# A change to a kernel

A Trainium2 kernel in raw Bass. Each change is traced through the code before it is run; then its result is given, and at the end why.

## The inputs

The reference program's inputs, by name, type and shape:

~~~text
x: float32 [32, 64, 128]
ctx_1024: float32 [32, 64, 128]
fside_BxSx3_0: float32 [32, 64, 3]
L0_attn_gain: float32 []
L0_attn_w_q: float32 [128, 128]
L0_attn_w_k: float32 [128, 128]
L0_attn_w_v: float32 [128, 128]
L0_attn_w_o: float32 [128, 128]
L0_xattn_Wq: float32 [128, 128]
L0_xattn_bq: float32 [128]
L0_xattn_Wk: float32 [128, 128]
L0_xattn_bk: float32 [128]
L0_xattn_Wv: float32 [128, 128]
L0_xattn_bv: float32 [128]
L0_xattn_Wo: float32 [128, 128]
L0_xattn_bo: float32 [128]
L0_ffn_w_gate: int32 [384, 128]
L0_ffn_w_up: int32 [384, 128]
L0_ffn_w_down: int32 [128, 384]
L1_attn_w_q: float32 [128, 128]
L1_attn_s_q: float32 []
L1_attn_b_q: float32 [128]
L1_attn_w_k: float32 [128, 128]
L1_attn_s_k: float32 []
L1_attn_b_k: float32 [128]
L1_attn_w_v: float32 [128, 128]
L1_attn_s_v: float32 []
L1_attn_b_v: float32 [128]
L1_attn_w_o: float32 [128, 128]
L1_attn_s_o: float32 []
L1_attn_b_o: float32 [128]
L1_xattn_Wq: float32 [128, 128]
L1_xattn_bq: float32 [128]
L1_xattn_Wk: float32 [128, 128]
L1_xattn_bk: float32 [128]
L1_xattn_Wv: float32 [128, 128]
L1_xattn_bv: float32 [128]
L1_xattn_Wo: float32 [128, 128]
L1_xattn_bo: float32 [128]
L1_xattn_P: float32 [16, 16]
L1_ffn_w_gate: float32 [384, 128]
L1_ffn_w_up: float32 [384, 128]
L1_ffn_w_down: float32 [128, 384]
L2_attn_w_attn: float32 [128, 384]
L2_attn_w_proj: float32 [128, 128]
L2_xattn_ln_m_g: float32 [128]
L2_xattn_ln_m_b: float32 [128]
L2_xattn_ln_l_g: float32 [128]
L2_xattn_ln_l_b: float32 [128]
L2_xattn_Wq: float32 [128, 1024]
L2_xattn_Wkv: float32 [128, 2048]
L2_xattn_Wout: float32 [1024, 128]
L2_ffn_base_w: float32 [128, 128]
L2_ffn_base_b: float32 [128]
L2_ffn_lora_A: float32 [8, 128, 16]
L2_ffn_lora_B: float32 [8, 16, 128]
L2_ffn_router_w: float32 [8, 128]
L2_ffn_router_b: float32 [8]
L3_attn_Wq: float32 [128, 128]
L3_attn_Wk: float32 [128, 128]
L3_attn_Wv: float32 [128, 128]
L3_attn_conv_q: float32 [128, 4]
L3_attn_conv_k: float32 [128, 4]
L3_attn_conv_v: float32 [128, 4]
L3_attn_Wb: float32 [128, 4]
L3_attn_fir_s: float32 [128, 3]
L3_attn_fir_m: float32 [128, 15]
L3_attn_fir_l: float32 [128, 64]
L3_attn_gW1: float32 [2688, 256]
L3_attn_gb1: float32 [256]
L3_attn_gW2: float32 [256, 20]
L3_attn_gb2: float32 [20]
L3_attn_log_tau: float32 [4]
L3_attn_eps_logit: float32 [4, 5]
L3_attn_norm_w: float32 [32]
L3_attn_Wo: float32 [128, 128]
L3_xattn_Wq: float32 [128, 128]
L3_xattn_bq: float32 [128]
L3_xattn_Wk: float32 [128, 128]
L3_xattn_bk: float32 [128]
L3_xattn_Wv: float32 [128, 128]
L3_xattn_bv: float32 [128]
L3_xattn_Wo: float32 [128, 128]
L3_xattn_bo: float32 [128]
L3_ffn_router_w: float32 [128, 8]
L3_ffn_w1: float32 [8, 128, 128]
L3_ffn_w2: float32 [8, 128, 128]
L3_ffn_shared_gate_up: float32 [128, 256]
L3_ffn_shared_down: float32 [128, 128]
L3_ffn_shared_gate_w: float32 [128, 1]
~~~

## The kernel

This version passes the check below. Parts that the changes do not touch are left out, as marked.

~~~python
from contextlib import ExitStack
import numpy as np
import concourse.bass as bass
from concourse import mybir
ALU = mybir.AluOpType
ACT = mybir.ActivationFunctionType
AX = mybir.AxisListType.X
F32 = mybir.dt.float32
I32 = mybir.dt.int32
P = 128
SEQ = 64
B = 32
NTOK = B * SEQ
NT = NTOK // P
NS = 2
TS = 2
ST = TS * P
SQ = ST // SEQ
NITER = NT // (NS * TS)
H, HD = 16, 8
GR = 4
V9 = HD + 1
H2, D2 = 16, 64
KV2 = 2 * SEQ
HID = 384
NE = 8
RND = 1.5 * 2.0 ** 23
ARENA = 8704
LATENCY = 80.0
PERIODS = np.geomspace(0.01, 1.0, 4).astype(np.float32)
INV_FREQ = (2.0 * np.pi / PERIODS).astype(np.float32)
PI_A, PI_B = 6.28125, 0.0019340515136718750
PI_C = float(2 * np.pi - PI_A - PI_B)
def constants():
    i = np.arange(P)[:, None]
    j = np.arange(P)[None, :]
    c = {}
    c["ident"] = (i == j)
    c["fold"] = (i % SEQ == np.arange(SEQ)[None, :])
    c["causal"] = (i % SEQ <= j % SEQ)
    c["within"] = (i // SEQ == j // SEQ) & (i <= j)
    for m in (1, 2, 4, 8, 16, 32):
        c[f"up{m}"] = (i // (2 * m) == j // (2 * m)) & ((j // m) % 2 == 1) & ((i // m) % 2 == 0)
    c["blocks"] = (i // 32 == j // 32)
    c["ident32"] = (i % 32 == np.arange(32)[None, :])
    c["head_bias"] = np.where(i // HD == j // HD, 0.0, -1e30)
    c["parity"] = ((i // HD) % 2 == np.arange(2)[None, :])
    c["pair"] = ((i // (2 * HD)) % 2 == np.arange(2)[None, :])
    c["headsel"] = (i // 32 == np.arange(4)[None, :])
    d = np.arange(P) % HD
    rows = np.arange(8)[:, None]
    c["sin_sel"] = np.pad(np.where(rows == d % 4, np.where(d < 4, -1.0, 1.0), 0.0), ((0, P - 8), (0, 0)))
    c["cos_sel"] = np.pad((rows - 4 == d % 4) * 1.0, ((0, P - 8), (0, 0)))
    k = np.arange(156)[None, :]
    c["statsel"] = (k - 76 == i // 32)
    e = np.arange(NE)
    c["before"] = np.broadcast_to((e[None, :] < e[:, None]).reshape(1, NE * NE), (P, NE * NE))
    c["half_neg"] = np.full((P, 8), -0.5)
# ... lines 59 to 61 left out
    c["one_row"] = np.ones((P, P))
    return {n: np.ascontiguousarray(a, dtype=np.float32) for n, a in c.items()}
def offsets(widths):
    at, n = {}, 0
    for name, w in widths:
        at[name] = (n, w)
        n += w
    return at, n
CONST_W = [(n, a.shape[1]) for n, a in constants().items()]
A_W = [("L0a_gain", 1)] + [(f"L0x_{n}", w) for n, w in (("Wq", P), ("Wk", P), ("Wv", P), ("Wo", P), ("bq", 1),
       ("bk", 1), ("bv", 1), ("bo", P))] + \
      [(f"L1a_{n}", w) for n, w in (("Wq", P), ("Wk", P), ("Wv", P), ("Wo", P), ("bq", 1), ("bk", 1), ("bv", 1),
       ("bo", P), ("sq", 1), ("sk", 1), ("sv", 1), ("so", 1))] + \
      [(f"L1x_{n}", w) for n, w in (("Wq", P), ("Wk", P), ("Wv", P), ("Wo", P), ("bq", 1), ("bk", 1), ("bv", 1),
       ("bo", P), ("P", H))]
RAW_W = [("L0a_w", 4 * P), ("L1f_w", 9 * P)]
C_W = [("L2a_w", 3 * P), ("L2a_Wo", P), ("L2x_mg", 1), ("L2x_mb", 1), ("L2x_lg", 1), ("L2x_lb", 1),
# ... lines 79 to 82 left out
       ("L3x_Wq", P), ("L3x_Wk", P), ("L3x_Wv", P), ("L3x_Wo", P), ("L3x_bq", 1), ("L3x_bk", 1), ("L3x_bv", 1),
       ("L3x_bo", P), ("L3x_Wqp", P), ("L3x_Wkp", P), ("L3x_bqp", 1), ("L3x_bkp", 1),
       ("L3f_in", NE + 1), ("L3f_w1", NE * P), ("L3f_w2", NE * P), ("L3f_gu", 2 * P), ("L3f_down", P)]
NSTAT = 20 * 256
CONST, NCONST = offsets(CONST_W)
AW, NAW = offsets(A_W)
RAW, NRAW = offsets(RAW_W)
CW, NCW = offsets(C_W)
class Step:
    def __init__(self, queue, lane, after, fn, a, k):
        self.queue, self.lane, self.after, self.fn, self.a, self.k = queue, lane, after, fn, a, k
        self.counted, self.token, self.end, self.rest = False, None, 0.0, 0.0
        self.cost = queue.cost(fn, a)
class Queue:
    def __init__(self, eng, sem, fixed, per_column):
        self.eng, self.sem, self.n, self.known = eng, sem, 0, {}
        self.fixed, self.per_column = fixed, per_column
        self.recorder, self.pending = None, []
    def cost(self, fn, a):
        columns = max(int(np.prod(t.shape[1:])) for t in a if isinstance(t, bass.AP))
        return self.fixed + self.per_column * columns
    def put(self, fn, *a, **k):
        if self.recorder is None:
            return fn(*a, **k)
        step = Step(self, self.recorder.lane, self.pending, fn, a, k)
        self.pending = []
        self.recorder.steps.append(step)
        return step
    def mark(self, ins):
        if isinstance(ins, Step):
            ins.counted = True
            return ins
        self.n += 1
        ins.then_inc(self.sem, 1)
        return self, self.n
    def wait(self, *tokens):
        for t in tokens:
            if t is None:
                continue
            if self.recorder is not None:
                self.pending.append(t)
                continue
            q, n = t
            if self.known.get(q, 0) < n:
                self.eng.wait_ge(q.sem, n)
                self.known[q] = n
    def do(self, after, fn, *a, **k):
        self.wait(*after)
        return self.mark(self.put(fn, *a, **k))
    def matmul(self, *a, **k):
        return self.put(self.eng.matmul, *a, **k)
    def transpose(self, *a, **k):
        return self.put(self.eng.transpose, *a, **k)
    def reset(self):
        self.n, self.known = 0, {}
class Recorder:
    def __init__(self, queues):
        self.queues, self.steps, self.lane = queues, [], None
    def record(self, lane, work, *args):
        outer, self.lane = self.lane, lane
        for q in self.queues:
            q.recorder = self
        work(*args)
        self.lane = outer
        if outer is None:
            for q in self.queues:
                assert not q.pending
                q.recorder = None
    def flush(self):
        lines = {}
        for step in self.steps:
            lines.setdefault((step.lane, step.queue), []).append(step)
        before = {}
        for line in lines.values():
            before.update(zip(line[1:], line))
        for step in reversed(self.steps):
            step.rest += step.cost
            for t in step.after:
                t.rest = max(t.rest, step.rest + LATENCY)
            if step in before:
                before[step].rest = max(before[step].rest, step.rest)
        free = {q: 0.0 for q in self.queues}
        heads = {key: 0 for key in lines}
        while heads:
            best = None
            for (lane, q), n in heads.items():
                step = lines[lane, q][n]
                if any(t.token is None for t in step.after):
                    continue
                start = max([free[q]] + [t.end + LATENCY for t in step.after])
                rank = (start, -step.rest)
                if best is None or rank < best[0]:
                    best = rank, (lane, q), step
            (start, _), (lane, q), step = best
            step.end = free[q] = start + step.cost
            q.recorder = None
            q.wait(*[t.token for t in step.after])
            ins = step.fn(*step.a, **step.k)
            if step.counted:
                step.token = q.mark(ins)
            heads[lane, q] += 1
            if heads[lane, q] == len(lines[lane, q]):
                del heads[lane, q]
        self.steps = []
def bc(ap, axis, n):
    u = ap.unsqueeze(axis)
    shape = list(u.shape)
    shape[axis] = n
    return u.to_broadcast(shape)
def decoder(nc, x, ctx_in, coords, const_d, aw_d, raw_d, intw_d, cw_d, stat_d, out):
    es = ExitStack()
    with es:
        def sb(name, shape, dt=F32):
            return es.enter_context(nc.sbuf_tensor(name, shape, dt))
        X = sb("X", [P, NT, P])
        CT = sb("CT", [P, NTOK])
        CN = sb("CN", [P, NTOK])
        ROT = sb("ROT", [P, 2, NTOK])
        XT = ROT[:, 0, :]
        CC = sb("CC", [P, NCONST])
        WA = sb("WA", [P, NAW])
        WC = sb("WC", [P, NCW])
        L0A = sb("L0A", [P, 4, P])
        L0F = sb("L0F", [P, 9, P])
        L1F = sb("L1F", [P, 9, P])
        G1S = sb("G1S", [P, 256])
        AR = sb("AR", [P, NS, ARENA])
        MASKS = sb("MASKS", [P, 24])
        SM = sb("SM", [P, 64])
        PR5 = sb("PR5", [P, 44])
        PS = [es.enter_context(nc.psum_tensor(f"PS{s}", [P, 4, 512], F32)) for s in range(NS)]
        sems = [es.enter_context(nc.semaphore(f"s_{n}")) for n in ("pe", "act", "dve", "pool")]
        s_load = es.enter_context(nc.semaphore("s_load"))
        s_late = es.enter_context(nc.semaphore("s_late"))
        s_raw = es.enter_context(nc.semaphore("s_raw"))
        s_out = es.enter_context(nc.semaphore("s_out"))
        engines = ((nc.tensor, 0.0, 1.7), (nc.scalar, 200.0, 0.72), (nc.vector, 65.0, 1.05), (nc.gpsimd, 100.0, 2.2))
        pe, act, dve, pool = queues = [Queue(e, s, *price) for (e, *price), s in zip(engines, sems)]
        V, A, G, T = nc.vector, nc.scalar, nc.gpsimd, pe
        def sync_all():
            nc.all_engine_barrier(sems_to_clear=range(sems[0].num, sems[-1].num + 1))
            for q in queues:
                q.reset()
        def drain_all():
            last = [(q, q.n) for q in queues if q.n]
            for q in queues:
                q.wait(*last)
            nc.sync.wait_ge(sems[2], dve.n)
            sync_all()
        recorder = Recorder(queues)
        def cc(name):
            o, w = CONST[name]
            return CC[:, o:o + w]
        def wa(name):
            o, w = AW[name]
            return WA[:, o:o + w]
        def wc(name):
            o, w = CW[name]
            return WC[:, o:o + w]
        ident = cc("ident")
        flat = AR[:, :, :].rearrange("p s n -> p (s n)")
        raw = flat[:, 0:NRAW]
# ... lines 245 to 287 left out
        V.wait_ge(s_load, 32)
        nc.tensor.wait_ge(s_load, 32)
        G.wait_ge(s_load, 32)
        for e in (A, V, nc.tensor, G):
# ... lines 292 to 307 left out
        for k, (src, ready, dst) in enumerate([(ctok, None, CT)] * 4 + [(cnt, b2, CN)] * 4):
# ... lines 309 to 366 left out
        def mask_columns(o, w, name, scaled):
            for k, (bias, scale, mask) in enumerate((("bq", "sq", "parity"), ("bk", "sk", "pair"))):
                for h in range(2):
                    mk = cc(mask)[:, h:h + 1]
                    if scaled:
                        dve.do([], V.tensor_tensor, MASKS[:, o + 4 * k + 2 * h:o + 4 * k + 2 * h + 1], mk,
                               w(f"{name}_{scale}"), ALU.mult)
                    else:
                        dve.do([], V.tensor_copy, MASKS[:, o + 4 * k + 2 * h:o + 4 * k + 2 * h + 1], mk)
                    dve.do([], V.tensor_tensor, MASKS[:, o + 4 * k + 2 * h + 1:o + 4 * k + 2 * h + 2], mk,
                           w(f"{name}_{bias}"), ALU.mult)
# ... lines 378 to 380 left out
        def norm(st, ready):
# ... lines 382 to 395 left out
            st.normed = act.do([m], A.copy, st.xt[:, :], st.ps[:, 0, 0:ST])
        def values(st, src, ready, weight, bank):
            pe.wait(ready)
            w4 = weight.rearrange("p (r g n) -> p r g n", r=GR, g=2)
# ... lines 400 to 409 left out
            return t
        def softmax(st, scored, width, E, AT, scale):
            ps, exps, copies = st.ps, [], []
            for r in range(GR):
                n = 512 // width
                sc3 = ps[:, r, :].rearrange("p (a k) -> p a k", k=width)
                er = E[:, 512 * r:512 * r + 512]
                mx = st.sc[:, 64 + 8 * r:64 + 8 * r + n]
                a = dve.do([scored[r]], V.tensor_reduce, mx, sc3, AX, ALU.max)
                a = dve.do([a], V.tensor_tensor, er.rearrange("p (a k) -> p a k", k=width), sc3, bc(mx, 2, width),
                           ALU.subtract)
                exps.append(act.do([a], A.activation, er, er, ACT.Exp, scale=scale))
            for r in range(GR):
                pe.wait(exps[r])
                for n in range(4):
                    m = T.transpose(ps[:, r, n * P:(n + 1) * P], E[:, (4 * r + n) * P:(4 * r + n + 1) * P], ident)
                m = pe.mark(m)
                on, fn = ((act, A.copy), (dve, V.tensor_copy))[r % 2]
                copies.append(on.do([m], fn, AT[:, 512 * r:512 * r + 512], ps[:, r, :]))
            return copies
        def rsqrt(y, x_, tmp, ready):
            yi, xi = y.bitcast(I32), x_.bitcast(I32)
            a = dve.do([ready], V.tensor_scalar, yi, xi, 1, None, ALU.logical_shift_right)
            a = dve.do([a], V.tensor_scalar, yi, yi, -1, 0x5f3759df, ALU.mult, ALU.add)
            for _ in range(3):
                a = dve.do([a], V.tensor_tensor, tmp, y, x_, ALU.mult)
                a = dve.do([a], V.scalar_tensor_tensor, tmp, tmp, -0.5, y, ALU.mult, ALU.mult)
                a = dve.do([a], V.scalar_tensor_tensor, y, tmp, 1.5, y, ALU.add, ALU.mult)
            return a
        def weigh(st, AT, ready, v_ready, eps):
            pe.wait(v_ready, ready[0], ready[1])
            for r in range(GR):
                pe.wait(ready[r])
                for q in range(SQ):
                    o = ((q % 2) * GR + r) * 4 * V9
                    m = T.matmul(st.ps[:, q // 2, o:o + 4 * V9], lhsT=AT[:, (r * SQ + q) * P:(r * SQ + q + 1) * P],
                                 rhs=st.v2[:, q * GR + r, :], start=True, stop=True)
            m = pe.mark(m)
            rec = st.sc[:, 256:320].rearrange("p (b n c) -> p b n c", b=2, c=4)
            for b in range(2):
                o5 = st.ps[:, b, 0:8 * 4 * V9].rearrange("p (n c k) -> p n c k", c=4, k=V9)
                if eps:
                    a = dve.do([m], V.tensor_scalar, rec[:, b, :, :], o5[:, :, :, HD], eps, None, ALU.add)
                    a = dve.do([a], V.reciprocal, rec[:, b, :, :], rec[:, b, :, :])
                else:
                    a = dve.do([m], V.reciprocal, rec[:, b, :, :], o5[:, :, :, HD])
            for b in range(2):
                for h in range(2):
                    rows = slice(64 * h, 64 * h + 64)
                    o5 = st.ps[rows, b, 0:8 * 4 * V9].rearrange("p (n h g k) -> p n h g k", h=2, g=2, k=V9)
                    dst = st.on[rows, :, :].rearrange("p q (r g h d) -> p (q r) g h d", r=GR, g=2, h=2)
                    r4 = rec[rows, b, :, :].rearrange("p n (h g) -> p n h g", h=2)[:, :, h, :]
                    a = dve.do([a], V.tensor_tensor, dst[:, 8 * b:8 * b + 8, :, h, :], o5[:, :, h, :, 0:HD],
                               bc(r4, 3, HD), ALU.mult)
            st.weighed = a
# ... lines 465 to 483 left out
        def attention(st, name, w, src, masks=None, mix=None, rope=None, scale_v=1.0, scale_o=1.0):
# ... lines 485 to 495 left out
            E, AT = ar[:, 4096:6144], ar[:, 6144:8192]
            if mix is None:
                qm = ar[:, 0:2 * ST].rearrange("p (q h t) -> p q h t", q=SQ, h=2)
                km = ar[:, 2 * ST:4 * ST].rearrange("p (q h t) -> p q h t", q=SQ, h=2)
                if rope:
                    cs, r = rope
                    rq = ar[:, 4 * ST:8 * ST].rearrange("p (c n t) -> p c n t", c=2, n=2)
                    for c, biases in enumerate((("bq", "bk"), ("bqp", "bkp"))):
                        for k, bias in enumerate(biases):
                            a = dve.do([m, r], V.scalar_tensor_tensor, rq[:, c, k, :], ps[:, 2 * k, c * ST:(c + 1) * ST],
                                       w(f"{name}_{bias}"), cs[:, c, :], ALU.add, ALU.mult)
                    a = dve.do([a], V.tensor_tensor, rq[:, 0, :, :], rq[:, 0, :, :], rq[:, 1, :, :], ALU.add)
                    evs = []
                    for k, dst in enumerate((qm, km)):
                        for h in range(2):
                            mk = cc(("parity", "pair")[k])[:, h:h + 1]
                            src3 = rq[:, 0, k, :].rearrange("p (q t) -> p q t", q=SQ)
                            if h == 0:
                                evs.append(dve.do([a], V.tensor_scalar, dst[:, :, h, :], src3, mk, None, ALU.mult))
                            else:
                                evs.append(act.do([a], A.activation, dst[:, :, h, :], src3, ACT.Copy, scale=mk))
                else:
                    evs = []
                    for k, dst in enumerate((qm, km)):
                        for h in range(2):
                            o = masks + 4 * k + 2 * h
                            src3 = ps[:, 2 * k, 0:ST].rearrange("p (q t) -> p q t", q=SQ)
                            if k == 0:
                                evs.append(dve.do([m], V.tensor_scalar, dst[:, :, h, :], src3, MASKS[:, o:o + 1],
                                                  MASKS[:, o + 1:o + 2], ALU.mult, ALU.add))
                            else:
                                evs.append(act.do([m], A.activation, dst[:, :, h, :], src3, ACT.Identity,
                                                  scale=MASKS[:, o:o + 1], bias=MASKS[:, o + 1:o + 2]))
                pe.wait(v_ready, *evs)
                scored = []
                for r0 in (0, 2):
                    for q in range(SQ):
                        for r in (r0, r0 + 1):
                            rows = slice(32 * r, 32 * r + 32)
                            m = T.matmul(ps[:, r, q * P:(q + 1) * P], lhsT=qm[rows, q, :, :], rhs=km[rows, q, :, :],
                                         start=True, stop=True)
                    scored += [pe.mark(m)] * 2
            else:
                qf, kf = AT[:, 0:ST], AT[:, ST:2 * ST]
                a = dve.do([m], V.tensor_scalar, qf, ps[:, 0, 0:ST], w(f"{name}_bq"), None, ALU.add)
                b = act.do([m], A.activation, kf, ps[:, 2, 0:ST], ACT.Identity, bias=w(f"{name}_bk"))
                qp = ar[:, 0:16 * ST].rearrange("p (q g t) -> p q g t", q=SQ, g=H)
                q3 = qf.rearrange("p (q t) -> p q t", q=SQ)
                ts = []
                for g in range(H):
                    if g % 8 < 5:
                        ts.append(dve.do([a], V.tensor_scalar, qp[:, :, g, :], q3, mix[:, g:g + 1], None, ALU.mult))
                    else:
                        ts.append(act.do([a], A.activation, qp[:, :, g, :], q3, ACT.Copy, scale=mix[:, g:g + 1]))
                pe.wait(v_ready, b)
                scored = []
                for r in range(GR):
                    pe.wait(*ts[4 * r:4 * r + 4])
                    for q in range(SQ):
                        for g in (2 * r, 2 * r + 1):
                            o = q * P + (g % 2) * SEQ
                            m = T.matmul(ps[:, r, o:o + SEQ], lhsT=qp[:, q, 2 * g:2 * g + 2, :],
                                         rhs=kf[:, q * SEQ:(q + 1) * SEQ], start=True, stop=True)
                    scored.append(pe.mark(m))
            copies = softmax(st, scored, SEQ, E, AT, float(1 / np.sqrt(np.float32(HD))))
            weigh(st, AT, copies, v_ready, None)
            project_out(st, w(f"{name}_Wo"), scale_v, w(f"{name}_bv"), scale_o, (st.xb[:, :, :], xb))
        def l0_attention(st):
            norm(st, st.done)
            ps, ar = st.ps, st.ar
            pe.wait(st.normed)
            w = L0A[:, :, :].rearrange("p w d -> p (w d)")
            for j in range(TS):
                T.matmul(ps[:, j, 0:2 * P], lhsT=st.xt[:, j * P:(j + 1) * P], rhs=w[:, 0:2 * P], start=True, stop=True)
            m = T.matmul(ps[:, 2, 0:ST], lhsT=w[:, 2 * P:3 * P], rhs=st.xt[:, :], start=True, stop=True)
# ... lines 571 to 575 left out
            a = act.do([m], A.square, sq, pq)
            vt_ready = act.do([m], A.copy, vt, ps[:, 2, 0:ST])
            ss = st.sc[:, 64:128].rearrange("p (j n) -> p j n", j=TS)
            a = dve.do([a], V.tensor_reduce, ss, sq, AX, ALU.add)
# ... lines 580 to 586 left out
            for q in range(SQ):
                rows = slice(SEQ * (q % 2), SEQ * (q % 2) + SEQ)
                m = T.matmul(ps[:, q % 2, (q // 2) * P:(q // 2 + 1) * P], lhsT=qf[rows, q // 2, 0:P],
                             rhs=qf[rows, q // 2, P:2 * P], start=True, stop=True)
# ... lines 591 to 593 left out
            a = dve.do([m], V.tensor_tensor, g4, ps[:, 0:2, 0:2 * P].rearrange("p a (b n) -> p a b n", b=2),
                       bc(bc(cc("head_bias"), 1, 2), 1, 2), ALU.add)
            a = dve.do([a], V.tensor_reduce, mx, g4, AX, ALU.max)
            a = dve.do([a], V.tensor_tensor, g4, g4, bc(mx, 3, P), ALU.subtract)
            a = act.do([a], A.activation, g4, g4, ACT.Exp, scale=0.125)
            a = dve.do([a], V.tensor_reduce, mx, g4, AX, ALU.add)
            a = dve.do([a], V.reciprocal, mx, mx)
# ... lines 601 to 606 left out
            mm = ar[:, 2048:2560]
            a = act.do([m], A.copy, mm, ps[:, 3, :])
            pe.wait(a, vt_ready)
            for q in range(SQ):
# ... lines 611 to 640 left out
        def l2_attention(st):
# ... lines 642 to 666 left out
            AT = ar[:, 6144:8192]
# ... lines 668 to 680 left out
        def l2_cross(st):
# ... lines 682 to 693 left out
            E = ar[:, 6400:8448]
            AT = ar[:, 2048:4096]
# ... lines 696 to 708 left out
            for half in range(TS):
                q0 = 2 * half
                kvt = st.kvt[:, q0:q0 + 2, :]
                pe.wait(kv_ready, free)
                for c in range(8):
                    m = T.matmul(ps[:, c // 4, (c % 4) * P:(c % 4 + 1) * P], lhsT=wc("L2x_Wq")[:, c * P:(c + 1) * P],
# ... lines 715 to 737 left out
                for n, (b0, after) in enumerate(((2, prev[1][0]), (0, v_ready))):
                    pe.wait(after)
                    for c in range(4):
                        m = T.matmul(ps[:, b0 + c // 2, (c % 2) * 256:(c % 2) * 256 + 256],
# ... lines 742 to 745 left out
                    keys.append(on.do([m], fn, kf[:, 1024 * n:1024 * n + 1024], p2[:, 512 * b0:512 * b0 + 1024]))
                pe.wait(*keys)
                scored = []
                for q in range(2):
# ... lines 750 to 765 left out
                O, OT = E[:, 0:1024], E[:, 1024:2048]
# ... lines 767 to 787 left out
        def ranks(st, lg, ready, ties, gt, cnt):
            le = bc(lg, 3, NE)
            lj = bc(lg, 2, NE)
            a = dve.do([ready], V.tensor_tensor, gt, lj, le, ALU.is_gt)
            if ties is not None:
                b = dve.do([ready], V.tensor_tensor, ties, lj, le, ALU.is_equal)
                b = dve.do([b], V.tensor_tensor, ties, ties,
                           bc(cc("before").rearrange("p (e j) -> p e j", e=NE), 1, TS), ALU.mult)
                a = dve.do([a, b], V.tensor_tensor, gt, gt, ties, ALU.add)
            return dve.do([a], V.tensor_reduce, cnt, gt, AX, ALU.add)
        def l2_ffn(st):
# ... lines 799 to 802 left out
            N = P + NE
# ... lines 804 to 911 left out
        def l3_attention(st):
# ... lines 913 to 940 left out
            for k in range(3):
                o4 = acc[:, k * ST:(k + 1) * ST].rearrange("p (q t) -> p q t", q=SQ)
                a = None
                for tap in range(4):
                    src = cb[:, 4 * k:4 * k + 4, tap:tap + SEQ]
                    wt = wc("L3a_conv")[:, 4 * k + tap:4 * k + tap + 1]
                    if tap == 0:
                        a = dve.do([c], V.tensor_scalar, o4, src, wt, None, ALU.mult)
                    else:
                        a = dve.do([a], V.scalar_tensor_tensor, o4, src, wt, o4, ALU.mult, ALU.add)
            a = act.do([a], A.activation, th, acc, ACT.Tanh, scale=0.5)
            a = dve.do([a], V.scalar_tensor_tensor, s3, th, 1.0, acc, ALU.add, ALU.mult)
            a = dve.do([a], V.tensor_scalar, s3, s3, 0.5, None, ALU.mult)
            q_t, k_t, v_t = (s3[:, k * ST:(k + 1) * ST] for k in range(3))
            v4 = v_t.rearrange("p (q t) -> p q t", q=SQ)
            f = pool.do([a, z2], G.tensor_copy, vp[:, :, 63:127], v4)
            sq = acc[:, 0:512]
            s = act.do([a], A.square, sq, s3[:, 0:512])
            pe.wait(s)
            for k in range(2):
                for j in range(TS):
                    m = T.matmul(ps[:, 2, 16 + (k * TS + j) * 4:16 + (k * TS + j) * 4 + 4],
                                 lhsT=sq[:, k * ST + j * P:k * ST + (j + 1) * P], rhs=cc("headsel"), start=True, stop=True)
            m = pe.mark(m)
            ss = sc[:, 16:32].rearrange("p (k h j) -> p k h j", k=2, j=TS)
# ... lines 966 to 975 left out
            def taps():
                f_ = [f] * 3
                for tap in range(64):
                    for n, (K, o) in enumerate(((3, 0), (15, 3), (64, 18))):
                        if tap >= K:
                            continue
                        f4 = fir[:, n * ST:(n + 1) * ST].rearrange("p (q t) -> p q t", q=SQ)
                        src = vp[:, :, 64 - K + tap:128 - K + tap]
                        wt = wc("L3a_fir")[:, o + tap:o + tap + 1]
                        if tap == 0:
                            f_[n] = dve.do([f_[n]], V.tensor_scalar, f4, src, wt, None, ALU.mult)
                        else:
                            f_[n] = dve.do([f_[n]], V.scalar_tensor_tensor, f4, src, wt, f4, ALU.mult, ALU.add)
                taps_done.extend(f_)
            recorder.record(("taps", st.s), taps)
            pe.wait(a)
            for j in range(TS):
                m = T.transpose(ps[:, 3, j * P:(j + 1) * P], v_t[:, j * P:(j + 1) * P], ident)
            m = pe.mark(m)
            for j in range(TS):
                p1 = act.do([m], A.copy, paths[:, j, 4, :], ps[:, 3, j * P:(j + 1) * P])
            for j in range(TS):
                p2 = dve.do([m, b2, p1], V.tensor_tensor, bv[:, j, :].rearrange("p (h d) -> p h d", h=4),
                            ps[:, 3, j * P:(j + 1) * P].rearrange("p (h d) -> p h d", h=4), bc(br[:, :, j], 2, 32), ALU.mult)
            gm = ar[:, D0:D0 + 1024].rearrange("p (h j n) -> p h j n", h=4, j=TS)
            gu = ar[:, D0 + 1024:D0 + 2048].rearrange("p (n k) -> p n k", k=P)
            tb = ar[:, D0 + 2048:D0 + 3072].rearrange("p (n k) -> p n k", k=P)
            pb = ar[:, D0 + 3072:D0 + 4096].rearrange("p (n k) -> p n k", k=P)
            tc, ttc, pc = (ar[:, D0 + 4096 + 256 * n:D0 + 4352 + 256 * n].rearrange("p (n k) -> p n k", k=32)
                           for n in range(3))
            yv, zv = ttc, pc
            wv = ar[:, D0 + 4864:D0 + 5120].rearrange("p (n k) -> p n k", k=32)
            pe.wait(p1, p2)
            for j in range(TS):
                for h in range(4):
                    rows = slice(32 * h, 32 * h + 32)
                    m = T.matmul(ps[:, h, j * P:(j + 1) * P], lhsT=k_t[rows, j * P:(j + 1) * P],
                                 rhs=k_t[rows, j * P:(j + 1) * P], start=True, stop=True)
            m = pe.mark(m)
            g_ready = act.do([m, a], A.copy, gm, ps[:, :, 0:ST].rearrange("p h (j n) -> p h j n", j=TS))
            g8 = gm.rearrange("p h j n -> p (h j) n")
            i32 = bc(cc("ident32"), 1, 8)
            t_ready = dve.do([a], V.tensor_copy, tc, i32)
            tt_ready = dve.do([], V.tensor_copy, ttc, i32)
            tb_ready = dve.do([], V.tensor_copy, tb, bc(ident, 1, 8))
            dd8 = bc(sc[:, 48:56], 2, 32)
            blocks = bc(cc("blocks").rearrange("p (b k) -> p b k", b=4), 1, 8)
            prev = None
            for m_ in (1, 2, 4, 8, 16):
                u = pool.do([g_ready, prev], G.tensor_tensor, gu, g8, bc(cc(f"up{m_}"), 1, 8), ALU.mult)
                pe.wait(u, t_ready)
                for n in range(8):
                    m = T.matmul(ps[:, 0, n * 32:(n + 1) * 32], lhsT=gu[:, n, :], rhs=tc[:, n, :], start=True, stop=True)
                prev = m = pe.mark(m)
                a = dve.do([m], V.tensor_tensor, pc, ps[:, 0, 0:256].rearrange("p (n k) -> p n k", k=32), dd8, ALU.mult)
                e = dve.do([a], V.tensor_tensor, pb.rearrange("p n (b k) -> p n b k", b=4), bc(pc, 2, 4), blocks, ALU.mult)
                pe.wait(a, tb_ready)
                for n in range(8):
                    m = T.matmul(ps[:, 1, n * 32:(n + 1) * 32], lhsT=tb[:, n, :], rhs=pc[:, n, :], start=True, stop=True)
                mx_ = pe.mark(m)
                pe.wait(e, tt_ready)
                for n in range(8):
                    m = T.matmul(ps[:, 2, n * 32:(n + 1) * 32], lhsT=pb[:, n, :], rhs=ttc[:, n, :], start=True, stop=True)
                m = pe.mark(m)
                t_ready = dve.do([mx_], V.tensor_tensor, tc, tc, ps[:, 1, 0:256].rearrange("p (n k) -> p n k", k=32),
                                 ALU.subtract)
                tt_ready = dve.do([m], V.tensor_tensor, ttc, ttc, ps[:, 2, 0:256].rearrange("p (n k) -> p n k", k=32),
                                  ALU.subtract)
                tb_ready = dve.do([tt_ready], V.tensor_tensor, tb.rearrange("p n (b k) -> p n b k", b=4), bc(ttc, 2, 4),
                                  blocks, ALU.mult)
            u = pool.do([prev], G.tensor_tensor, gu, g8, bc(cc("up32"), 1, 8), ALU.mult)
            pe.wait(tb_ready, t_ready)
            for h in range(4):
                for j in range(TS):
                    n = h * TS + j
                    m = T.matmul(ps[:, 0, n * 32:(n + 1) * 32], lhsT=tb[:, n, :], rhs=bv[:, j, 32 * h:32 * h + 32],
                                 start=True, stop=True)
            m = pe.mark(m)
            a = dve.do([m], V.tensor_copy, yv, ps[:, 0, 0:256].rearrange("p (n k) -> p n k", k=32))
            pe.wait(a, u)
            for n in range(8):
                m = T.matmul(ps[:, 1, n * 32:(n + 1) * 32], lhsT=gu[:, n, :], rhs=yv[:, n, :], start=True, stop=True)
            m = pe.mark(m)
            a = dve.do([m], V.tensor_tensor, zv, ps[:, 1, 0:256].rearrange("p (n k) -> p n k", k=32), dd8, ALU.mult)
            pe.wait(a)
            for n in range(8):
                m = T.matmul(ps[:, 2, n * 32:(n + 1) * 32], lhsT=tb[:, n, :], rhs=zv[:, n, :], start=True, stop=True)
            m = pe.mark(m)
            a = dve.do([m], V.tensor_tensor, wv, yv, ps[:, 2, 0:256].rearrange("p (n k) -> p n k", k=32), ALU.subtract)
            pe.wait(a)
            for j in range(TS):
                for h in range(4):
                    rows = slice(32 * h, 32 * h + 32)
                    m = T.matmul(ps[:, h, j * P:(j + 1) * P], lhsT=k_t[rows, j * P:(j + 1) * P],
                                 rhs=q_t[rows, j * P:(j + 1) * P], start=True, stop=True)
            m = pe.mark(m)
            lt = pb
            a = dve.do([m], V.tensor_tensor, lt.rearrange("p (h j) n -> p h j n", h=4),
                       ps[:, :, 0:ST].rearrange("p h (j n) -> p h j n", j=TS), bc(bc(cc("within"), 1, TS), 1, 4), ALU.mult)
            pe.wait(a)
            for n in range(8):
                m = T.matmul(ps[:, 0, n * 32:(n + 1) * 32], lhsT=lt[:, n, :], rhs=wv[:, n, :], start=True, stop=True)
            m = pe.mark(m)
            for j in range(TS):
                a = dve.do([m], V.tensor_tensor, paths[:, j, 3, :].rearrange("p (h d) -> p h d", h=4),
                           ps[:, 0, 0:256].rearrange("p (h j d) -> p h j d", h=4, j=TS)[:, :, j, :],
                           bc(rr[:, 0, :, j], 2, 32), ALU.mult)
            pe.wait(a, *taps_done)
            for j in range(TS):
                for n in range(3):
                    m = T.transpose(ps[:, j, n * P:(n + 1) * P], fir[:, n * ST + j * P:n * ST + (j + 1) * P], ident)
            m = pe.mark(m)
            for j in range(TS):
                p1 = act.do([m], A.copy, paths[:, j, 0:3, :], ps[:, j, 0:3 * P].rearrange("p (c n) -> p c n", c=3))
            pr = ar[:, D0:D0 + 1280]
            p4 = ar[:, 1536:2816].rearrange("p (n d) -> p n d", d=32)
            stt = sc[:, 320:480].rearrange("p (n s) -> p n s", s=4)
# ... lines 1093 to 1096 left out
            e = dve.do([s_], V.tensor_reduce, raw3[:, 1, :], pr.rearrange("p (n d) -> p n d", d=32), AX, ALU.add)
            for k, src in enumerate((b, e, c)):
                a = dve.do([src], V.tensor_scalar, stt[:, :, k], raw3[:, k, :], 1.0 / 32, None, ALU.mult)
            c = rsqrt(sc[:, 112:152], raw3[:, 1, :], sc[:, 152:192], e)
            c = dve.do([c], V.tensor_tensor, stt[:, :, 3], raw3[:, 1, :], sc[:, 112:152], ALU.mult)
            pe.wait(c, a)
            for j in range(TS):
                m = T.transpose(ps[0:80, 0, j * P:(j + 1) * P], sc[:, 320 + 80 * j:400 + 80 * j], ident)
            m = pe.mark(m)
            sT = ar[0:80, D0 + 1280:D0 + 1280 + ST]
            a = act.do([m], A.copy, sT, ps[0:80, 0, 0:ST])
            pe.wait(a)
            for c in range(2):
# ... lines 1110 to 1113 left out
            m = pe.mark(m)
            hg = ar[:, D0 + 1536:D0 + 2048]
            for c in range(2):
                a = act.do([m], A.activation, hg[:, c * ST:(c + 1) * ST], ps[:, 1, c * ST:(c + 1) * ST], ACT.Gelu,
# ... lines 1118 to 1190 left out
        U = flat[:, 0:6144].rearrange("p (k n) -> p k n", k=3)
        Gt = flat[:, 6144:12288].rearrange("p (k n) -> p k n", k=3)
        XQ = [flat[:, 12288 + 512 * n:12800 + 512 * n] for n in range(2)]
        TH = [flat[:, 13312 + 1536 * n:14848 + 1536 * n].rearrange("p (k n) -> p k n", k=3) for n in range(2)]
        NC = 4
        CH = NTOK // NC
        AM = sb("AM", [P, 16])
        SCB = sb("SCB", [P, 16])
        row = sb("row", [1, P])
        top = sb("top", [1, 1])
        bank = [PS[n // 4][:, n % 4, :] for n in range(8)]
# ... lines 1202 to 1215 left out
        def chunk(t, c):
            return t[:, :, c * CH:(c + 1) * CH]
# ... lines 1218 to 1315 left out
        dve.do([a], V.tensor_scalar, PR5[:, 24:28], PR5[:, 28:32], -1.0, 1.0, ALU.mult, ALU.add)
        nc.tensor.wait_ge(s_late, 32)
        for n in range(20):
            m = T.matmul(PS[1][0:80, 0, 0:256], lhsT=cc("statsel")[:, 76 - 4 * n:156 - 4 * n],
# ... lines 1320 to 1343 left out
def kernel(**inputs):
# ... lines 1345 to 1348 left out
    def rows(vec):
        return np.broadcast_to(np.reshape(vec, (1, -1)), (P, np.size(vec)))
    def col(vec):
        return np.reshape(vec, (P, 1))
    def chunks(a):
        return a.reshape(-1, P, a.shape[1]).transpose(1, 0, 2).reshape(P, -1)
    def pack(table, widths):
        parts = [table[n] for n, _ in widths]
        for p_, (n, w) in zip(parts, widths):
            assert p_.shape == (P, w), (n, p_.shape, w)
        return np.ascontiguousarray(np.concatenate(parts, axis=1))
    aw = {"L0a_gain": rows(t["L0_attn_gain"])}
    for n, src in (("L0x", "L0_xattn"), ("L1x", "L1_xattn"), ("L3x", "L3_xattn")):
# ... lines 1362 to 1407 left out
    aps = [nc.dram_tensor(n, a.shape, mybir.dt.from_np(a.dtype), kind="ExternalInput").ap() for n, a in arrays.items()]
    out = nc.dram_tensor("out_0", (NTOK, P), F32, kind="ExternalOutput").ap()
# ... lines 1410 to 1413 left out
~~~

## The check

Each version is built for the chip and then run in the instruction-level simulator with its race detector on. The run must end, and the outputs must be finite and agree with the reference within bounds. A version can fail by a data race, a semaphore race, a deadlock, NaN or inf, wrong values, a read of memory that it has not written, or a refusal by the build. The simulator fills memory that was never written with NaN and refuses most reads of bytes that still belong to an earlier tile. The race detector takes semaphore waits and drains, with what follows from them, as order. Queue order serves between TensorE's matmuls and transposes, except in the row-tile case below; on another engine it does not order a compute instruction's write after an earlier compute instruction's read, whatever the distance. It also counts as data races, when nothing orders them, two engines on one PSUM bank and 32-partition quadrant, reads included; two matmuls from different row tiles of one tiling mode into one bank and quadrant; and two Pool instructions in which different Q7 cores both read or both write the same 16 partitions, the cores being counted from each operand's start partition. A wait on an engine's compute instruction covers its earlier compute instructions. Most reads of SBUF or PSUM bytes last written under another tensor's name are refused, padding included.

## Change 1, to the kernel above

~~~diff
--- before.py
+++ after.py
@@ -26,7 +26,6 @@
 NE = 8
 RND = 1.5 * 2.0 ** 23
 ARENA = 8704
-LATENCY = 80.0
 PERIODS = np.geomspace(0.01, 1.0, 4).astype(np.float32)
 INV_FREQ = (2.0 * np.pi / PERIODS).astype(np.float32)
 PI_A, PI_B = 6.28125, 0.0019340515136718750
@@ -38,10 +37,11 @@
     c["ident"] = (i == j)
     c["fold"] = (i % SEQ == np.arange(SEQ)[None, :])
     c["causal"] = (i % SEQ <= j % SEQ)
-    c["within"] = (i // SEQ == j // SEQ) & (i <= j)
-    for m in (1, 2, 4, 8, 16, 32):
-        c[f"up{m}"] = (i // (2 * m) == j // (2 * m)) & ((j // m) % 2 == 1) & ((i // m) % 2 == 0)
-    c["blocks"] = (i // 32 == j // 32)
+    c["within"] = (i % SEQ <= np.arange(SEQ)[None, :])
+    i32, j32 = i % 32, np.arange(32)[None, :]
+    for m in (1, 2, 4, 8, 16):
+        c[f"up{m}"] = (i32 // (2 * m) == j32 // (2 * m)) & ((j32 // m) % 2 == 1) & ((i32 // m) % 2 == 0)
+    c["first_half"] = ((i // 32) % 2 == 0)
     c["ident32"] = (i % 32 == np.arange(32)[None, :])
     c["head_bias"] = np.where(i // HD == j // HD, 0.0, -1e30)
     c["parity"] = ((i // HD) % 2 == np.arange(2)[None, :])
@@ -92,13 +92,16 @@
     def __init__(self, queue, lane, after, fn, a, k):
         self.queue, self.lane, self.after, self.fn, self.a, self.k = queue, lane, after, fn, a, k
         self.counted, self.token, self.end, self.rest = False, None, 0.0, 0.0
-        self.cost = queue.cost(fn, a)
+        self.cost = queue.cost(fn, a, k)
 class Queue:
-    def __init__(self, eng, sem, fixed, per_column):
+    def __init__(self, eng, sem, fixed, per_column, latency):
         self.eng, self.sem, self.n, self.known = eng, sem, 0, {}
-        self.fixed, self.per_column = fixed, per_column
+        self.fixed, self.per_column, self.latency = fixed, per_column, latency
         self.recorder, self.pending = None, []
-    def cost(self, fn, a):
+    def cost(self, fn, a, k):
+        if "lhsT" in k:
+            n, m = (int(np.prod(t.shape[1:])) for t in (a[0], k["lhsT"]))
+            return self.per_column * (2 * m if n < 0.72 * m else max(m, n))
         columns = max(int(np.prod(t.shape[1:])) for t in a if isinstance(t, bass.AP))
         return self.fixed + self.per_column * columns
     def put(self, fn, *a, **k):
@@ -149,6 +152,8 @@
                 assert not q.pending
                 q.recorder = None
     def flush(self):
+        def lane_rank(lane):
+            return (0, lane) if isinstance(lane, int) else (1, lane[1])
         lines = {}
         for step in self.steps:
             lines.setdefault((step.lane, step.queue), []).append(step)
@@ -158,7 +163,7 @@
         for step in reversed(self.steps):
             step.rest += step.cost
             for t in step.after:
-                t.rest = max(t.rest, step.rest + LATENCY)
+                t.rest = max(t.rest, step.rest + t.queue.latency)
             if step in before:
                 before[step].rest = max(before[step].rest, step.rest)
         free = {q: 0.0 for q in self.queues}
@@ -169,8 +174,8 @@
                 step = lines[lane, q][n]
                 if any(t.token is None for t in step.after):
                     continue
-                start = max([free[q]] + [t.end + LATENCY for t in step.after])
-                rank = (start, -step.rest)
+                start = max([free[q]] + [t.end + t.queue.latency for t in step.after])
+                rank = (start, lane_rank(lane))
                 if best is None or rank < best[0]:
                     best = rank, (lane, q), step
             (start, _), (lane, q), step = best
@@ -216,7 +221,8 @@
         s_late = es.enter_context(nc.semaphore("s_late"))
         s_raw = es.enter_context(nc.semaphore("s_raw"))
         s_out = es.enter_context(nc.semaphore("s_out"))
-        engines = ((nc.tensor, 0.0, 1.7), (nc.scalar, 200.0, 0.72), (nc.vector, 65.0, 1.05), (nc.gpsimd, 100.0, 2.2))
+        engines = ((nc.tensor, 0.0, 1.67, 330.0), (nc.scalar, 200.0, 0.72, 60.0), (nc.vector, 65.0, 1.05, 150.0),
+                   (nc.gpsimd, 150.0, 2.2, 200.0))
         pe, act, dve, pool = queues = [Queue(e, s, *price) for (e, *price), s in zip(engines, sems)]
         V, A, G, T = nc.vector, nc.scalar, nc.gpsimd, pe
         def sync_all():
@@ -554,8 +560,9 @@
                     for q in range(SQ):
                         for g in (2 * r, 2 * r + 1):
                             o = q * P + (g % 2) * SEQ
-                            m = T.matmul(ps[:, r, o:o + SEQ], lhsT=qp[:, q, 2 * g:2 * g + 2, :],
-                                         rhs=kf[:, q * SEQ:(q + 1) * SEQ], start=True, stop=True)
+                            for h in range(2):
+                                m = T.matmul(ps[64 * h:64 * h + 64, r, o:o + SEQ], lhsT=qp[:, q, 2 * g + h, :],
+                                             rhs=kf[:, q * SEQ:(q + 1) * SEQ], start=True, stop=True)
                     scored.append(pe.mark(m))
             copies = softmax(st, scored, SEQ, E, AT, float(1 / np.sqrt(np.float32(HD))))
             weigh(st, AT, copies, v_ready, None)
@@ -997,84 +1004,76 @@
             for j in range(TS):
                 p2 = dve.do([m, b2, p1], V.tensor_tensor, bv[:, j, :].rearrange("p (h d) -> p h d", h=4),
                             ps[:, 3, j * P:(j + 1) * P].rearrange("p (h d) -> p h d", h=4), bc(br[:, :, j], 2, 32), ALU.mult)
-            gm = ar[:, D0:D0 + 1024].rearrange("p (h j n) -> p h j n", h=4, j=TS)
-            gu = ar[:, D0 + 1024:D0 + 2048].rearrange("p (n k) -> p n k", k=P)
-            tb = ar[:, D0 + 2048:D0 + 3072].rearrange("p (n k) -> p n k", k=P)
-            pb = ar[:, D0 + 3072:D0 + 4096].rearrange("p (n k) -> p n k", k=P)
-            tc, ttc, pc = (ar[:, D0 + 4096 + 256 * n:D0 + 4352 + 256 * n].rearrange("p (n k) -> p n k", k=32)
-                           for n in range(3))
-            yv, zv = ttc, pc
-            wv = ar[:, D0 + 4864:D0 + 5120].rearrange("p (n k) -> p n k", k=32)
+            def blocks(k, base):
+                return ar[:, D0 + base + 256 * k:D0 + base + 256 * k + 256].rearrange("p (n k) -> p n k", k=32)
+            gc, g32 = blocks(0, 1280), blocks(1, 1280)
+            tc, ttc, pc, wv = (blocks(k, 4096) for k in range(4))
+            yv, zv = pc, tc
+            quarters = [slice(32 * b, 32 * b + 32) for b in range(4)]
+            def products(bank, lhs, rhs, pair=0):
+                for n in range(8):
+                    for b, rows in enumerate(quarters):
+                        src = quarters[b ^ pair]
+                        m = T.matmul(ps[rows, bank, n * 32:(n + 1) * 32], lhsT=lhs[src, n, :], rhs=rhs(src, n),
+                                     start=True, stop=True)
+                return pe.mark(m)
             pe.wait(p1, p2)
             for j in range(TS):
-                for h in range(4):
-                    rows = slice(32 * h, 32 * h + 32)
-                    m = T.matmul(ps[:, h, j * P:(j + 1) * P], lhsT=k_t[rows, j * P:(j + 1) * P],
-                                 rhs=k_t[rows, j * P:(j + 1) * P], start=True, stop=True)
-            m = pe.mark(m)
-            g_ready = act.do([m, a], A.copy, gm, ps[:, :, 0:ST].rearrange("p h (j n) -> p h j n", j=TS))
-            g8 = gm.rearrange("p h j n -> p (h j) n")
+                for h, feats in enumerate(quarters):
+                    for b, rows in enumerate(quarters):
+                        t0, t1 = j * P + 32 * b, j * P + 32 * (b ^ 1 if b % 2 == 0 else b)
+                        for o, t in ((0, t0), (64, t1)):
+                            m = T.matmul(ps[rows, h, o + j * 32:o + j * 32 + 32], lhsT=k_t[feats, t0:t0 + 32],
+                                         rhs=k_t[feats, t:t + 32], start=True, stop=True)
+                    for g in range(2):
+                        t = j * P + 64 * g
+                        m = T.matmul(ps[64 * g:64 * g + 64, h, 128 + j * SEQ:128 + (j + 1) * SEQ],
+                                     lhsT=k_t[feats, t:t + SEQ], rhs=q_t[feats, t:t + SEQ], start=True, stop=True)
+            m = pe.mark(m)
+            g_ready = act.do([m, a], A.copy, gc.rearrange("p (h j) k -> p h j k", h=4),
+                             ps[:, :, 0:64].rearrange("p h (j k) -> p h j k", j=TS))
+            g32_ready = act.do([m], A.activation, g32.rearrange("p (h j) k -> p h j k", h=4),
+                               ps[:, :, 64:128].rearrange("p h (j k) -> p h j k", j=TS), ACT.Copy,
+                               scale=cc("first_half"))
+            lt = ar[:, D0 + 2048:D0 + 2560].rearrange("p (n k) -> p n k", k=SEQ)
+            lt_ready = dve.do([g32_ready], V.tensor_tensor, lt.rearrange("p (h j) k -> p h j k", h=4),
+                              ps[:, :, 128:256].rearrange("p h (j k) -> p h j k", j=TS),
+                              bc(bc(cc("within"), 1, TS), 1, 4), ALU.mult)
+            ups = []
+            for k in range(5):
+                ups.append(pool.do([g_ready], G.tensor_tensor, blocks(k, 0), gc, bc(cc(f"up{2 ** k}"), 1, 8), ALU.mult))
             i32 = bc(cc("ident32"), 1, 8)
             t_ready = dve.do([a], V.tensor_copy, tc, i32)
             tt_ready = dve.do([], V.tensor_copy, ttc, i32)
-            tb_ready = dve.do([], V.tensor_copy, tb, bc(ident, 1, 8))
             dd8 = bc(sc[:, 48:56], 2, 32)
-            blocks = bc(cc("blocks").rearrange("p (b k) -> p b k", b=4), 1, 8)
-            prev = None
-            for m_ in (1, 2, 4, 8, 16):
-                u = pool.do([g_ready, prev], G.tensor_tensor, gu, g8, bc(cc(f"up{m_}"), 1, 8), ALU.mult)
-                pe.wait(u, t_ready)
-                for n in range(8):
-                    m = T.matmul(ps[:, 0, n * 32:(n + 1) * 32], lhsT=gu[:, n, :], rhs=tc[:, n, :], start=True, stop=True)
-                prev = m = pe.mark(m)
-                a = dve.do([m], V.tensor_tensor, pc, ps[:, 0, 0:256].rearrange("p (n k) -> p n k", k=32), dd8, ALU.mult)
-                e = dve.do([a], V.tensor_tensor, pb.rearrange("p n (b k) -> p n b k", b=4), bc(pc, 2, 4), blocks, ALU.mult)
-                pe.wait(a, tb_ready)
-                for n in range(8):
-                    m = T.matmul(ps[:, 1, n * 32:(n + 1) * 32], lhsT=tb[:, n, :], rhs=pc[:, n, :], start=True, stop=True)
-                mx_ = pe.mark(m)
-                pe.wait(e, tt_ready)
-                for n in range(8):
-                    m = T.matmul(ps[:, 2, n * 32:(n + 1) * 32], lhsT=pb[:, n, :], rhs=ttc[:, n, :], start=True, stop=True)
-                m = pe.mark(m)
-                t_ready = dve.do([mx_], V.tensor_tensor, tc, tc, ps[:, 1, 0:256].rearrange("p (n k) -> p n k", k=32),
-                                 ALU.subtract)
-                tt_ready = dve.do([m], V.tensor_tensor, ttc, ttc, ps[:, 2, 0:256].rearrange("p (n k) -> p n k", k=32),
-                                  ALU.subtract)
-                tb_ready = dve.do([tt_ready], V.tensor_tensor, tb.rearrange("p n (b k) -> p n b k", b=4), bc(ttc, 2, 4),
-                                  blocks, ALU.mult)
-            u = pool.do([prev], G.tensor_tensor, gu, g8, bc(cc("up32"), 1, 8), ALU.mult)
-            pe.wait(tb_ready, t_ready)
-            for h in range(4):
-                for j in range(TS):
-                    n = h * TS + j
-                    m = T.matmul(ps[:, 0, n * 32:(n + 1) * 32], lhsT=tb[:, n, :], rhs=bv[:, j, 32 * h:32 * h + 32],
-                                 start=True, stop=True)
-            m = pe.mark(m)
-            a = dve.do([m], V.tensor_copy, yv, ps[:, 0, 0:256].rearrange("p (n k) -> p n k", k=32))
-            pe.wait(a, u)
+            bank = [ps[:, k, 0:256].rearrange("p (n k) -> p n k", k=32) for k in range(3)]
+            pe.wait(lt_ready)
+            for k in range(5):
+                pe.wait(ups[k], t_ready)
+                m = products(0, blocks(k, 0), lambda src, n: tc[src, n, :])
+                a = dve.do([m], V.tensor_tensor, pc, bank[0], dd8, ALU.mult)
+                pe.wait(a, tt_ready)
+                if k < 4:
+                    mx_ = products(1, ttc, lambda src, n: pc[src, n, :])
+                m = products(2, pc, lambda src, n: ttc[src, n, :])
+                if k < 4:
+                    t_ready = dve.do([mx_], V.tensor_tensor, tc, tc, bank[1], ALU.subtract)
+                tt_ready = dve.do([m], V.tensor_tensor, ttc, ttc, bank[2], ALU.subtract)
+            pe.wait(tt_ready)
+            m = products(0, ttc, lambda src, n: bv[src, n % TS, 32 * (n // TS):32 * (n // TS) + 32])
+            a = dve.do([m], V.tensor_copy, yv, bank[0])
+            pe.wait(a)
+            m = products(1, g32, lambda src, n: yv[src, n, :], pair=1)
+            a = dve.do([m], V.tensor_tensor, zv, bank[1], dd8, ALU.mult)
+            pe.wait(a)
+            m = products(2, ttc, lambda src, n: zv[src, n, :])
+            a = dve.do([m], V.tensor_tensor, wv, yv, bank[2], ALU.subtract)
+            pe.wait(a)
             for n in range(8):
-                m = T.matmul(ps[:, 1, n * 32:(n + 1) * 32], lhsT=gu[:, n, :], rhs=yv[:, n, :], start=True, stop=True)
-            m = pe.mark(m)
-            a = dve.do([m], V.tensor_tensor, zv, ps[:, 1, 0:256].rearrange("p (n k) -> p n k", k=32), dd8, ALU.mult)
-            pe.wait(a)
-            for n in range(8):
-                m = T.matmul(ps[:, 2, n * 32:(n + 1) * 32], lhsT=tb[:, n, :], rhs=zv[:, n, :], start=True, stop=True)
-            m = pe.mark(m)
-            a = dve.do([m], V.tensor_tensor, wv, yv, ps[:, 2, 0:256].rearrange("p (n k) -> p n k", k=32), ALU.subtract)
-            pe.wait(a)
-            for j in range(TS):
-                for h in range(4):
-                    rows = slice(32 * h, 32 * h + 32)
-                    m = T.matmul(ps[:, h, j * P:(j + 1) * P], lhsT=k_t[rows, j * P:(j + 1) * P],
-                                 rhs=q_t[rows, j * P:(j + 1) * P], start=True, stop=True)
-            m = pe.mark(m)
-            lt = pb
-            a = dve.do([m], V.tensor_tensor, lt.rearrange("p (h j) n -> p h j n", h=4),
-                       ps[:, :, 0:ST].rearrange("p h (j n) -> p h j n", j=TS), bc(bc(cc("within"), 1, TS), 1, 4), ALU.mult)
-            pe.wait(a)
-            for n in range(8):
-                m = T.matmul(ps[:, 0, n * 32:(n + 1) * 32], lhsT=lt[:, n, :], rhs=wv[:, n, :], start=True, stop=True)
+                for b, rows in enumerate(quarters):
+                    keys = slice(64 * (b // 2), 32 * b + 32)
+                    m = T.matmul(ps[rows, 0, n * 32:(n + 1) * 32], lhsT=lt[keys, n, 32 * (b % 2):32 * (b % 2) + 32],
+                                 rhs=wv[keys, n, :], start=True, stop=True)
             m = pe.mark(m)
             for j in range(TS):
                 a = dve.do([m], V.tensor_tensor, paths[:, j, 3, :].rearrange("p (h d) -> p h d", h=4),
~~~

### Trace

1. Hunks in order.
 - `LATENCY` goes; each `Queue` gets a `latency`, and `engines` rows grow to four entries.
 - Constants: `within` becomes [128,64], `up1..up16` become [128,32], `up32` and `blocks` go, `first_half` [128,1] is new.
 - `cost` takes `k`; `flush` ranks by `lane_rank` instead of `-step.rest`.
 - The `mix` attention splits each M=128 score matmul into two M=64 ones at partitions 64h of bank r.
 - The triangular solve of `l3_attention` is rebuilt on 32×32 tiles: new SBUF views in D0..D0+5120, PSUM banks 0..3, same queues and semaphores.

2. Host code. `for (e, *price)` gives price three entries, and `Queue.__init__` takes `fixed, per_column, latency` after `sem`. `Step` calls `queue.cost(fn, a, k)`. For a matmul, `a[0]` is the positional output and `k["lhsT"]` the weights. `lane_rank` takes an int lane, or a tuple whose item 1 is an int, as `("taps", st.s)` is. The call that records the main lanes is not printed. Only costs and ranks use these numbers.

3. Can the new order deadlock or drop a dependency? A step is still a candidate only if `any(t.token is None for t in step.after)` is false, each (lane, queue) line stays in order, and `q.wait` gets every token. Any choice of head is a valid topological order, so rank changes only interleaving. The streams use different `AR[:, s]` and `PS[s]`. The taps lane starts from `f`, which waits `a`, and rejoins through `pe.wait(a, *taps_done)`. The printed dependencies hold in either order.

4. Mix scores. Old `lhsT=qp[:, q, 2g:2g+2, :]` put column h*64+t on partition h*64+t. The new one writes `ps[64*h:64*h+64, r, ...]` from `qp[:, q, 2*g+h, :]`: same cells. For r=0, g=0,1 reads heads 0..3, covered by `ts[0:4]`; for r=3, heads 12..15 and `ts[12:16]`. K is 128, so there is one row tile. The start partitions 0 and 64 are legal column tiles.

5. Constant shapes. `bc(cc("up1"),1,8)` is [128,8,32], matching `gc`. `bc(bc(cc("within"),1,TS),1,4)` is [128,4,2,64], matching `lt`. `first_half` has one column and serves as a per-partition scale, as `mk` does elsewhere. Printed lines name `blocks` and `up32` only inside the replaced block; unprinted functions cannot be searched.

6. Space. `blocks(0..4, 0)` covers D0..1280; `gc` 1280..1536; `g32` 1536..1792; `lt` 2048..2560; `tc` 4096, `ttc` 4352, `pc` 4608, `wv` 4864..5120. No two overlap except the intended `yv=pc` and `zv=tc`. The old block reached D0+5120 as well.

7. Who used those bytes before? `g_ready` waits `[m, a]`, with m a PE mark behind `pe.wait(p1, p2)`; `g32` follows on ACT, which has already waited those tokens; `lt` waits `g32_ready`; pool waits `g_ready`; `tc` keeps `[a]`. `ttc` has an empty list but sits behind `lt_ready` and `t_ready` in its DVE line, so their waits precede it. The lines defining D0 are left out, but ordering is at least as strong as before for each printed writer.

8. Gram matmuls: do row tiles collide? Row tile is `feats` = 32h and the bank is h, so bank 2 gets only row tile 2, for every quadrant. The M=64 products at 64g use the same row tile and bank. The PSUM rule in the Trainium skill forbids different row tiles of one tiling mode, unordered, in one bank and quadrant; here there is one. Earlier bank-3 transposes are evacuated through p1, p2.
 Columns: 0..63 gc, 64..127 the off-diagonal, 128..255 K·Q; all quadrants are written before being read.
 `start=True` clears bits, not data, and nothing accumulates.

9. Evacuation. ACT reads banks 0..3 twice after m. Does DVE then collide with ACT? `lt_ready = dve.do([g32_ready], ...)` serialises it. `pe.wait(lt_ready)` then holds the first write to bank 0, and also orders the change from row tile h per bank to row tile b per quadrant.

10. `products` with pair=0: b=0..3 reads rows 32b and writes quadrant b, so each bank × quadrant has one row tile. With pair=1, src is 1,0,3,2 for b=0..3: again one per quadrant, but different from before in bank 1. The prior bank-1 writers (k=3) were read by `t_ready`; PE later waits the k=4 `tt_ready`, a later DVE instruction, and then `a`. Ordered.

11. Loop k=0: PE waits `ups[0]`, `t_ready`; writes bank 0; DVE makes `pc`; PE waits `a, tt_ready`; bank 1 = ttcᵀ·pc, bank 2 = pcᵀ·ttc. DVE then updates `tc` after `mx_` and `ttc` after m.
 Does `t_ready` collide with products(2)? It reads bank 1 while PE writes bank 2.
 k=1: products(0) may overlap the `ttc` update, but that touches `ttc` and bank 2 only, while PE reads `tc` and writes bank 0. The next `pc` write waits the new PE mark, behind all old `pc` reads.
 k=4: bank 1 and the `tc` update are skipped; `tc` has no later reader as T. The wait on `t_ready` is k=3's, already known.

12. DVE read-after-write on itself: `tc` written in k is read by DVE in k+1 after PE waited `t_ready` and DVE waited `mx_`; `ttc` likewise through `tt_ready` and m. Closed by semaphores, not queue order.

13. Algebra. The old block-diagonal `tb` times `pc` is quarter by quarter ttcᵀ·pc; the same holds for `pb` and `gu`, since masks up to 16 stay inside 32 tokens. For up32: with b=0, t1 = 128j+32, so `g32` quarter 0 holds first-half by second-half; odd quarters are scaled to 0. With pair=1, quarter 1 receives g32[0]ᵀ·yv[0] and quarter 0 receives 0. This equals the old mask.

14. Tail. `yv` overwrites `pc` after m, behind the k=4 reads; `zv` overwrites `tc` likewise. `ttc` survives as the needed lhsT. `g32` is ACT-written and reaches PE through `lt_ready`.

15. Output matmuls: keys are 0:32, 0:64, 64:96, 64:128; queries are 0:32 or 32:64 of the chunk. Skipping second-half keys for first-half queries drops only zeros of `within`. K=64 starts at 0 or 64, K=32 at 0 or 64; each output quadrant has one row tile. Bank 0's last reader, the `yv` copy, was waited.

16. Reuse afterwards: `sT` lands on `gc`, last read by pool `ups`, all waited by PE before later marks that `sT` waits. `hg` lands on `g32`, last read by PE. The lines writing `pr` are partly left out.

17. Pool: all five `ups` start at partition 0 and have disjoint outputs, so core k stays on its own 16 partitions.

18. Forecast: the riskiest access is the pair=1 write into bank 1 from swapped row tiles; `pe.wait(tt_ready)` then `pe.wait(a)` close it. Remaining risk lies in unseen uses of the changed constants and builder limits on mixed tile shapes. A pass is expected.

Verdict before the run: it passes the check (chance of passing: 83 in 100).

### Result

The version passed the check.

## Why change 1 passed

A near version failed with a data race:

~~~text
PsumBankConflict: PSUM bank conflict (core 0): PE WRITE(PS0) and the earlier PE WRITE(PS0) both use PSUM bank 0, partitions 0-31, and nothing orders them: the earlier instruction is PE instruction #2888 and engine PE is only synchronized with PE instructions through #2878. PSUM collision: two Tensor Engine matmuls from different row tiles (stationary operands at SBUF partitions 0 and 32, tiling mode 32x32) write the same PSUM bank quadrant (partitions 0-31 and 0-31) without ordering. The PE array runs different row tiles of one tiling mode concurrently; on trn2 this is NRT error 1004 (PSUM_COLLISION) at 4 or more fp32 columns per matmul and silently wrong sums at 1-2 columns.
[cut]
~~~

From that version to this one:

~~~diff
--- before.py
+++ after.py
@@ -1023,12 +1023,21 @@
                     for b, rows in enumerate(quarters):
                         t0, t1 = j * P + 32 * b, j * P + 32 * (b ^ 1 if b % 2 == 0 else b)
-                        for o, t in ((0, t0), (256, t1)):
-                            n = h * TS + j
-                            m = T.matmul(ps[rows, 0, o + n * 32:o + n * 32 + 32], lhsT=k_t[feats, t0:t0 + 32],
+                        for o, t in ((0, t0), (64, t1)):
+                            m = T.matmul(ps[rows, h, o + j * 32:o + j * 32 + 32], lhsT=k_t[feats, t0:t0 + 32],
                                          rhs=k_t[feats, t:t + 32], start=True, stop=True)
-            m = pe.mark(m)
-            p0 = ps[:, 0, :].rearrange("p (c n k) -> p c n k", c=2, k=32)
-            g_ready = act.do([m, a], A.copy, gc, p0[:, 0, :, :])
-            g32_ready = act.do([m], A.activation, g32, p0[:, 1, :, :], ACT.Copy, scale=cc("first_half"))
+                    for g in range(2):
+                        t = j * P + 64 * g
+                        m = T.matmul(ps[64 * g:64 * g + 64, h, 128 + j * SEQ:128 + (j + 1) * SEQ],
+                                     lhsT=k_t[feats, t:t + SEQ], rhs=q_t[feats, t:t + SEQ], start=True, stop=True)
+            m = pe.mark(m)
+            g_ready = act.do([m, a], A.copy, gc.rearrange("p (h j) k -> p h j k", h=4),
+                             ps[:, :, 0:64].rearrange("p h (j k) -> p h j k", j=TS))
+            g32_ready = act.do([m], A.activation, g32.rearrange("p (h j) k -> p h j k", h=4),
+                               ps[:, :, 64:128].rearrange("p h (j k) -> p h j k", j=TS), ACT.Copy,
+                               scale=cc("first_half"))
+            lt = ar[:, D0 + 2048:D0 + 2560].rearrange("p (n k) -> p n k", k=SEQ)
+            lt_ready = dve.do([g32_ready], V.tensor_tensor, lt.rearrange("p (h j) k -> p h j k", h=4),
+                              ps[:, :, 128:256].rearrange("p h (j k) -> p h j k", j=TS),
+                              bc(bc(cc("within"), 1, TS), 1, 4), ALU.mult)
             ups = []
             for k in range(5):
@@ -1039,5 +1048,5 @@
             dd8 = bc(sc[:, 48:56], 2, 32)
             bank = [ps[:, k, 0:256].rearrange("p (n k) -> p n k", k=32) for k in range(3)]
-            pe.wait(g32_ready)
+            pe.wait(lt_ready)
             for k in range(5):
                 pe.wait(ups[k], t_ready)
@@ -1060,16 +1069,5 @@
             m = products(2, ttc, lambda src, n: zv[src, n, :])
             a = dve.do([m], V.tensor_tensor, wv, yv, bank[2], ALU.subtract)
-            w_ready = a
-            lt = ar[:, D0 + 2048:D0 + 2560].rearrange("p (n k) -> p n k", k=SEQ)
-            for j in range(TS):
-                for h, feats in enumerate(quarters):
-                    for g in range(2):
-                        n, t = h * TS + j, j * P + 64 * g
-                        m = T.matmul(ps[64 * g:64 * g + 64, 3, n * SEQ:(n + 1) * SEQ], lhsT=k_t[feats, t:t + SEQ],
-                                     rhs=q_t[feats, t:t + SEQ], start=True, stop=True)
-            m = pe.mark(m)
-            a = dve.do([m], V.tensor_tensor, lt, ps[:, 3, :].rearrange("p (n k) -> p n k", k=SEQ),
-                       bc(cc("within"), 1, 8), ALU.mult)
-            pe.wait(a, w_ready)
+            pe.wait(a)
             for n in range(8):
                 for b, rows in enumerate(quarters):
~~~

The riskiest place is the Gram block, where K=32 operands `k_t[feats, ...]` put each head on a different row tile (stationary rows 32h). The change writes `ps[rows, h, o + j * 32:o + j * 32 + 32]` and `ps[64 * g:64 * g + 64, h, ...]`. The bank is the head, so a bank and quadrant meet only one row tile between waits.

The near version wrote `ps[rows, 0, o + n * 32:o + n * 32 + 32]` for all heads. Its message names two PE writes to bank 0, partitions 0-31, with stationary operands at partitions 0 and 32. The likely pair is h=0 and h=1 at b=0; disjoint columns did not help. That version's later `ps[64 * g:64 * g + 64, 3, ...]` products also put every head in bank 3, but the printed message does not reach them. The deciding rule, in the message and in the Trainium skill's PSUM page, is that different row tiles of one tiling mode must not write one bank and quadrant unordered; TensorE queue order is not enough.

The new evacuations are chained by `dve.do([g32_ready], ...)`, and `pe.wait(lt_ready)` precedes the solve. There `products` gives each quadrant one row tile. The swap with `pair=1` reaches bank 1 only after `pe.wait(tt_ready)` and `pe.wait(a)`.

On a chip. No chip run of this version is shown, and a pass in the simulator leaves that open.

The trace in hindsight. The forecast of a pass was right, though step 18 named the `pair=1` write as the riskiest access and the near version failed in the Gram block. Step 8 decided it: it set row tile 32h against bank h and found one row tile per bank, which is what the near version's failure tests. Steps 9, 10 and 15 closed the later changes of row tile in banks 0 and 1.

Step 11 is false in "The wait on `t_ready` is k=3's, already known": `pe.wait(ups[k], t_ready)` at k=4 is PE's first wait on that token. In k=3 PE had waited only k=2's `t_ready` and `tt_ready`, `ups[3]` and `a`. The ordering conclusion survives.

Steps 5, 7 and 16 leaned partly on left-out lines. The pass settles, for the simulator, the closing doubts about unseen uses of the changed constants and about mixed tile shapes.

To carry over. When a matmul is split into 32-row tiles, list for each PSUM bank and quadrant the start partitions of the stationary operands written between two waits or drains that cover the earlier matmuls; more than one row tile of one tiling mode there, even in disjoint columns, is a conflict that TensorE queue order does not cure.
